# A change to a kernel

A Trainium2 kernel in Tile for eight cores. Each change is traced through the code before it is run; then its result is given, and at the end why.

## The inputs

From the reference program:

~~~python
kernel_name = 'mk_hybrid_d1_jaxref_r8_706317'
~~~

The reference program's inputs, by name, type and shape, before any split over the cores:

~~~text
L0_attn_a_hidden_states: bfloat16 [8, 256, 256]
L0_attn_a_wq: bfloat16 [256, 256]
L0_attn_a_wk: bfloat16 [256, 256]
L0_attn_a_wv: bfloat16 [256, 256]
L0_attn_a_wo: bfloat16 [256, 256]
L0_attn_a_bern_u: bfloat16 [1, 16]
L0_attn_b_wq: bfloat16 [256, 3072]
L0_attn_b_wkv_a: bfloat16 [256, 128]
L0_attn_b_wkv_b: bfloat16 [64, 4096]
L0_attn_b_wo: bfloat16 [2048, 256]
L0_attn_b_kv_norm_scale: bfloat16 [64]
L0_ffn_W_gate: bfloat16 [16, 256]
L0_ffn_W_qkv: bfloat16 [768, 256]
~~~

## The kernel

This version passes the check below. Parts that the changes do not touch are left out, as marked.

~~~python
import ml_dtypes
import numpy as np
from concourse import mybir
F32 = mybir.dt.float32
BF = mybir.dt.bfloat16
H = mybir.dt.float16
U32 = mybir.dt.uint32
ALU = mybir.AluOpType
AX = mybir.AxisListType
AF = mybir.ActivationFunctionType
ALL = ("core_a", "core_b", "hbm")
NEG = -1.0e30
NMM, NSC, NW = 3, 4, 28
def input_shard_spec():
    return {
        "L0_attn_a_hidden_states": (ALL, None, None),
        "L0_attn_b_wq": (None, ALL),
        "L0_attn_b_wkv_b": (None, ALL),
        "L0_attn_b_wo": (ALL, None),
    }
def _consts():
    p = np.arange(128)
# ... lines 23 to 28 left out
    m16 = np.zeros((128, 2, 16), np.float32)
    for hg in range(2):
        m16[p, hg, hg * 8 + p // 16] = 1
    parts["m16"] = m16.reshape(128, 32)
    blkm = np.zeros((128, 256), np.float32)
# ... lines 34 to 36 left out
    rk = np.zeros((128, 128), np.float32)
# ... lines 38 to 64 left out
def kernel(tc, ins, outs):
# ... lines 66 to 73 left out
    with tc.sbuf_pool(name="cst", bufs=1) as cp, tc.sbuf_pool(name="wrk", bufs=2) as wp_, tc.psum_pool(name="ps", bufs=1) as pp:
        lane = [0]
        class Lane:
            def tile(self, shape, dt, name, bufs=2):
                return wp_.tile(shape, dt, name=f"{name}_{lane[0]}", bufs=bufs)
        wp = Lane()
        def ps_mm(dt=F32):
            return pp.tile([128, 512 if dt == F32 else 1024], dt, name="mm", tag="mm", bufs=NMM)
        def ps_sc(dt=F32):
            return pp.tile([128, 512 if dt == F32 else 1024], dt, name="sc", tag="sc", bufs=NSC)
        def ps_o():
            return pp.tile([128, 512], F32, name="po", tag="po", bufs=1)
        mm = nc.tensor.matmul
        V, S, G, T = nc.vector, nc.scalar, nc.gpsimd, nc.tensor
        cb = cp.tile([128, blob.shape[1]], BF, name="cb")
        def C(name):
            o, n = offs[name]
            return cb[:, o:o + n]
        x0 = cp.tile([128, 2, 256], BF, name="x0")
        nc.sync.dma_start(out=x0[:], in_=xin[0].rearrange("(t p) d -> p t d", p=128))
        wraw = {}
        def load_w(name, eng):
            w = ins[name]
            r = w.shape[0] // 128
            t = cp.tile([128, r, 256], BF, name="raw_" + name)
            eng.dma_start(out=t[:], in_=w.rearrange("(t p) d -> p t d", p=128))
            wraw[name] = t
        io = offs["ident"][1]
        nc.scalar.dma_start(out=cb[:, 0:io], in_=cdram[:, 0:io])
        load_w("L0_attn_a_wk", nc.sync)
        load_w("L0_attn_a_wq", nc.scalar)
        neghalf = cp.tile([128, 1], F32, name="neghalf")
        G.memset(neghalf[:], -0.5)
        dumpow = cp.tile([128, 1], F32, name="dumpow")
        wz = cp.tile([128, 256], BF, name="wz")
        V.memset(wz[:], 0.0)
        dummy = cp.tile([128, 1], F32, name="dummy")
        S.activation(out=dummy[:], in_=wz[:, 0:1], func=AF.Exp)
        G.tensor_tensor(out=dumpow[:], in0=dummy[:], in1=neghalf[:], op=ALU.pow)
        tabA = cp.tile([128, 2, 256], F32, name="tabA")
        nc.sync.dma_start(out=tabA[:], in_=tdram[:].rearrange("p (a b) -> p a b", a=2))
        nc.sync.dma_start(out=cb[:, io:n1], in_=cdram[:, io:n1])
        load_w("L0_attn_a_wv", nc.sync)
        vbe = C("vbe").rearrange("p (a b c) -> p a b c", a=4, b=4)
        wqb = cp.tile([128, 2, 384], BF, name="wqb")
        nc.sync.dma_start(out=wqb[:], in_=ins["L0_attn_b_wq"].rearrange("(t p) d -> p t d", p=128))
        wkvb = cp.tile([64, 512], BF, name="wkvb")
        nc.sync.dma_start(out=wkvb[:], in_=ins["L0_attn_b_wkv_b"][:])
        wob = cp.tile([128, 2, 256], BF, name="wob")
        nc.sync.dma_start(out=wob[:], in_=ins["L0_attn_b_wo"].rearrange("(t p) d -> p t d", p=128))
        bu = cp.tile([16, 1], BF, name="bu")
        nc.sync.dma_start(out=bu[:], in_=ins["L0_attn_a_bern_u"].rearrange("o h -> h o"), allow_slow_non_contiguous=True)
        load_w("L0_attn_a_wo", nc.sync)
        load_w("L0_ffn_W_qkv", nc.sync)
        nc.sync.dma_start(out=cb[:, n1:], in_=cdram[:, n1:])
        wg_raw = cp.tile([16, 256], BF, name="wg_raw")
        nc.sync.dma_start(out=wg_raw[:], in_=ins["L0_ffn_W_gate"][:])
        wkvx = cp.tile([128, 2, 192], BF, name="wkvx")
        nc.sync.dma_start(out=wkvx[:, :, 0:128], in_=ins["L0_attn_b_wkv_a"].rearrange("(t p) d -> p t d", p=128))
        scl = cp.tile([128, 64], BF, name="scl")
        nc.sync.dma_start(out=scl[:], in_=ins["L0_attn_b_kv_norm_scale"][:].rearrange("(o d) -> o d", o=1).to_broadcast([128, 64]))
        tabB = cp.tile([128, 3, 256], H, name="tabB")
        nc.sync.dma_start(out=tabB[:], in_=tbdram[:].rearrange("p (a b) -> p a b", a=3))
        ident = C("ident")
        ident32 = cp.tile([128, 128], F32, name="ident32")
        V.tensor_copy(out=ident32[:], in_=ident)
        ident16 = cp.tile([128, 128], H, name="ident16")
        V.tensor_copy(out=ident16[:], in_=ident)
        ident16 = ident16[:]
        def rsqrt(var_ap, eps, scale=None):
            ve = wp.tile([128, 1], F32, name="ve")
            if scale is None:
                V.tensor_scalar(out=ve[:], in0=var_ap, scalar1=eps, scalar2=None, op0=ALU.add)
            else:
                V.tensor_scalar(out=ve[:], in0=var_ap, scalar1=scale, scalar2=eps, op0=ALU.mult, op1=ALU.add)
            rs = wp.tile([128, 1], F32, name="rs", bufs=4)
            G.tensor_tensor(out=rs[:], in0=ve[:], in1=neghalf[:], op=ALU.pow)
            return rs
        def ln_t(x_ap, hi, lo=None, clamp=False):
            st = wp.tile([128, 6], F32, name="bst")
            V.bn_stats(out=st[:], in_=x_ap)
            mv = wp.tile([128, 2], F32, name="bmv")
            V.bn_aggr(out=mv[:], in_=st[:])
            rs = rsqrt(mv[:, 1:2], 1e-5)
            dt = H if lo is None else F32
            h = wp.tile([128, 256], dt, name="hln" if lo is None else "hln32")
            V.tensor_scalar(out=h[:], in0=x_ap, scalar1=mv[:, 0:1], scalar2=rs[:], op0=ALU.subtract, op1=ALU.mult)
            if clamp:
                V.tensor_scalar(out=h[:], in0=h[:], scalar1=-10000.0, scalar2=10000.0, op0=ALU.max, op1=ALU.min)
            tp = ps_mm(dt)
            for i in range(2):
                T.transpose(tp[:, i * 128:i * 128 + 128], h[:, i * 128:i * 128 + 128], ident16 if lo is None else ident32[:])
            src = tp[:, 0:256].rearrange("p (a b) -> p a b", a=2)
            if lo is None:
                V.tensor_copy(out=hi, in_=src)
            else:
                S.copy(out=hi, in_=src)
                V.tensor_tensor(out=lo, in0=src, in1=hi, op=ALU.subtract)
        def transpose_w(raw, nrow, dst, eng):
            for half in range(2):
                for r0 in range(0, nrow, 4):
                    n = min(4, nrow - r0)
                    tp = ps_mm(BF)
                    for r in range(n):
                        T.transpose(tp[:, r * 128:r * 128 + 128], raw[:, r0 + r, half * 128:half * 128 + 128], ident)
                    if eng == "v":
                        V.tensor_copy(out=dst[:, half, r0 * 128:(r0 + n) * 128], in_=tp[:, 0:n * 128])
                    else:
                        S.copy(out=dst[:, half, r0 * 128:(r0 + n) * 128], in_=tp[:, 0:n * 128])
        def rot_cols(dst, src, n, d2, eng):
            s4 = src.rearrange("p a (n d) -> p a n d", n=n)
            d4 = dst.rearrange("p a (n d) -> p a n d", n=n)
            eng.tensor_scalar(out=d4[:, :, :, 0:d2], in0=s4[:, :, :, d2:2 * d2], scalar1=-1.0, scalar2=None, op0=ALU.mult)
            eng.tensor_copy(out=d4[:, :, :, d2:2 * d2], in_=s4[:, :, :, 0:d2])
        wps = ps_o()
        for _ in range(NW):
            mm(wps[:, 0:256], lhsT=wz[:, 0:128], rhs=wz[:], start=True, stop=True)
        hT = cp.tile([128, 2, 256], H, name="hTa")
        hTl = cp.tile([128, 2, 256], H, name="hTal")
        wqT = cp.tile([128, 2, 256], BF, name="wqT")
        wqR = cp.tile([128, 2, 256], BF, name="wqR")
        wkT = cp.tile([128, 2, 256], BF, name="wkT")
        wkR = cp.tile([128, 2, 256], BF, name="wkR")
        wvT = cp.tile([128, 2, 256], BF, name="wvT")
        for t in range(2):
            lane[0] = t
            ln_t(x0[:, t, :], hT[:, :, t * 128:t * 128 + 128], hTl[:, :, t * 128:t * 128 + 128], clamp=True)
        vbd = cp.tile([128, 256], H, name="vbd")
        G.memset(vbd[:], 0.0)
        va_m = cp.tile([128, 16, 17], H, name="va_m")
        va_l = cp.tile([128, 16, 17], H, name="va_l")
        G.memset(va_m[:, :, 16:17], 1.0)
        G.memset(va_l[:, :, 16:17], 0.0)
        vbdl = cp.tile([128, 256], H, name="vbdl")
        G.memset(vbdl[:], 0.0)
        m8t = cp.tile([128, 8, 160], BF, name="m8t")
        G.tensor_copy(out=m8t[:], in_=C("mask8")[:, :, None].to_broadcast([128, 8, 160]))
        m8 = m8t[:]
        lane[0] = 0
        transpose_w(wraw["L0_attn_a_wk"], 2, wkT, "s")
        rot_cols(wkR[:], wkT[:], 16, 8, V)
        lane[0] = 1
        transpose_w(wraw["L0_attn_a_wq"], 2, wqT, "s")
        rot_cols(wqR[:], wqT[:], 16, 8, V)
        lane[0] = 0
        transpose_w(wraw["L0_attn_a_wv"], 2, wvT, "s")
        kr = cp.tile([128, 2, 160], H, name="kr")
        krl = cp.tile([128, 2, 160], H, name="krl")
        qr = cp.tile([128, 2, 256], H, name="qr")
        qrl = cp.tile([128, 2, 256], H, name="qrl")
        kbd = cp.tile([128, 2, 8, 160], H, name="kbd")
        kbe = cp.tile([128, 2, 8, 32], H, name="kbe")
        kbdl = cp.tile([128, 2, 8, 160], H, name="kbdl")
        kbel = cp.tile([128, 2, 8, 32], H, name="kbel")
        for hg in range(2):
            lane[0] = hg
            pk, pq = ps_sc(), ps_sc()
            for ps, ws in ((pk, (wkT, wkR)), (pq, (wqT, wqR))):
                for c, w in enumerate(ws):
                    for half in range(2):
                        for x in (hT, hTl):
                            mm(ps[:, c * 256:c * 256 + 256], lhsT=w[:, half, hg * 128:hg * 128 + 128], rhs=x[:, half, :], start=half == 0 and x is hT, stop=half == 1 and x is hTl)
            ka = wp.tile([128, 2, 160], F32, name="ka", bufs=1)
            qa = wp.tile([128, 2, 256], F32, name="qa", bufs=1)
            s3 = pk[:].rearrange("p (a b) -> p a b", a=2)
            for (a, b, c) in ((0, 128, 128), (128, 153, 0), (153, 160, 0)):
                V.tensor_tensor(out=ka[:, :, a:b], in0=s3[:, :, c:c + b - a], in1=tabA[:, :, c:c + b - a], op=ALU.mult)
            V.tensor_tensor(out=ka[:, 0], in0=ka[:, 0], in1=ka[:, 1], op=ALU.add)
            S.copy(out=kr[:, hg], in_=ka[:, 0])
            V.tensor_tensor(out=qa[:], in0=pq[:].rearrange("p (a b) -> p a b", a=2), in1=tabA[:], op=ALU.mult)
            V.tensor_tensor(out=kbd[:, hg], in0=kr[:, hg, None, :].to_broadcast([128, 8, 160]), in1=m8, op=ALU.mult)
            G.tensor_copy(out=kbe[:, hg], in_=kbd[:, hg, :, 128:160])
            V.tensor_tensor(out=qa[:, 0], in0=qa[:, 0], in1=qa[:, 1], op=ALU.add)
            S.copy(out=qr[:, hg], in_=qa[:, 0])
            (V if hg == 0 else G).tensor_tensor(out=krl[:, hg], in0=ka[:, 0], in1=kr[:, hg], op=ALU.subtract)
            (V if hg == 0 else G).tensor_tensor(out=kbdl[:, hg], in0=krl[:, hg, None, :].to_broadcast([128, 8, 160]), in1=m8, op=ALU.mult)
            G.tensor_copy(out=kbel[:, hg], in_=kbdl[:, hg, :, 128:160])
            G.tensor_tensor(out=qrl[:, hg], in0=qa[:, 0], in1=qr[:, hg], op=ALU.subtract)
        lane[0] = 0
        pv = ps_o()
        for half in range(2):
            for x in (hT, hTl):
                mm(pv[:, 0:256], lhsT=x[:, half, 128:256], rhs=wvT[:, half, :], start=half == 0 and x is hT, stop=False)
        hTe = cp.tile([128, 2, 2, 128], H, name="hTe")
        lane[0] = 1
        pe = ps_sc()
        for half in range(2):
            for i, x in enumerate((hT, hTl)):
                G.tensor_copy(out=hTe[:, i, half].rearrange("p (a b) -> p a b", a=4), in_=x[:, half, None, 0:32].to_broadcast([128, 4, 32]))
                mm(pe[:, 0:256], lhsT=hTe[:, i, half], rhs=wvT[:, half, :], start=half == 0 and i == 0, stop=half == 1 and i == 1)
        for half in range(2):
            for i, x in enumerate((hT, hTl)):
                mm(pe[0:16, 256:512], lhsT=x[:, half, 128:129].to_broadcast([128, 16]), rhs=wvT[:, half, :], start=half == 0 and i == 0, stop=half == 1 and i == 1)
        vb32 = wp.tile([128, 4, 4, 16], F32, name="vb32", bufs=1)
        vbh = cp.tile([128, 4, 4, 17], H, name="vbh")
        vbl = cp.tile([128, 4, 4, 17], H, name="vbl")
        V.tensor_tensor(out=vb32[:], in0=pe[:, 0:256].rearrange("p (a b c) -> p a b c", a=4, b=4), in1=vbe[:, :, :, 0:16], op=ALU.mult)
        G.tensor_copy(out=vbh[:, :, :, 16:17], in_=vbe[:, :, :, 16:17])
        G.memset(vbl[:, :, :, 16:17], 0.0)
        S.copy(out=vbh[:, :, :, 0:16], in_=vb32[:])
        V.tensor_tensor(out=vbl[:, :, :, 0:16], in0=vb32[:], in1=vbh[:, :, :, 0:16], op=ALU.subtract)
        q255 = cp.tile([128, 2, 2, 16], H, name="q255")
        for i, x in enumerate((qr, qrl)):
            V.tensor_tensor(out=q255[:, i], in0=x[:, :, 255:256].to_broadcast([128, 2, 16]), in1=C("m16").rearrange("p (a b) -> p a b", a=2), op=ALU.mult)
        p255 = ps_mm()
        for hg in range(2):
            mm(p255[0:16, 0:160], lhsT=q255[:, 0, hg, :], rhs=kr[:, hg, :], start=hg == 0, stop=False)
            mm(p255[0:16, 0:160], lhsT=q255[:, 1, hg, :], rhs=kr[:, hg, :], start=False, stop=False)
            mm(p255[0:16, 0:160], lhsT=q255[:, 0, hg, :], rhs=krl[:, hg, :], start=False, stop=hg == 1)
        nm255 = cp.tile([16, 1], F32, name="nm255")
        V.tensor_reduce(out=nm255[:], in_=p255[0:16, 0:153], axis=AX.X, op=ALU.max, negate=True)
        nb255 = cp.tile([16, 1], F32, name="nb255")
        V.tensor_scalar(out=nb255[:], in0=nm255[:], scalar1=0.25, scalar2=None, op0=ALU.mult)
        e255 = cp.tile([16, 160], F32, name="e255")
        z255 = cp.tile([16, 1], F32, name="z255")
        S.activation(out=e255[:, 0:153], in_=p255[0:16, 0:153], func=AF.Exp, bias=nb255[:], scale=0.25, accum_out=z255[:])
        sws = cp.tile([16, 4], F32, name="sws")
        V.reduce_sum(out=sws[:, 0:1], in_=e255[:, 1:128], axis=AX.X)
        V.tensor_scalar(out=sws[:, 1:2], in0=z255[:], scalar1=1e-6, scalar2=None, op0=ALU.mult)
        V.scalar_tensor_tensor(out=sws[:, 2:3], in0=sws[:, 0:1], scalar=1.0 / 127.0, in1=sws[:, 1:2], op0=ALU.mult, op1=ALU.add)
        V.reciprocal(out=sws[:, 3:4], in_=sws[:, 2:3])
        pb = cp.tile([16, 2], F32, name="pb")
        V.tensor_scalar(out=pb[:, 0:1], in0=e255[:, 0:1], scalar1=sws[:, 3:4], scalar2=1.0, op0=ALU.mult, op1=ALU.min)
        V.tensor_tensor(out=pb[:, 1:2], in0=pb[:, 0:1], in1=bu[:], op=ALU.is_gt)
        vb255 = wp.tile([16, 256], F32, name="vb255", bufs=1)
        V.scalar_tensor_tensor(out=vb255[:], in0=pe[0:16, 256:512], scalar=pb[:, 1:2], in1=C("blkm")[0:16, :], op0=ALU.mult, op1=ALU.mult)
        V.tensor_copy(out=vbd[0:16, :], in_=vb255[:])
        V.tensor_tensor(out=vbdl[0:16, :], in0=vb255[:], in1=vbd[0:16, :], op=ALU.subtract)
        mm(pv[:, 0:256], lhsT=C("rk"), rhs=vbd[:], start=False, stop=False)
        mm(pv[:, 0:256], lhsT=C("rk"), rhs=vbdl[:], start=False, stop=True)
        pv3 = pv[:, 0:256].rearrange("p (a b) -> p a b", a=16)
        S.copy(out=va_m[:, :, 0:16], in_=pv3)
        V.tensor_tensor(out=va_l[:, :, 0:16], in0=pv3, in1=va_m[:, :, 0:16], op=ALU.subtract)
        woT = cp.tile([128, 2, 256], BF, name="woT")
        x1 = [cp.tile([128, 256], F32, name=f"x1_{t}") for t in range(2)]
        def normalise(po, dt, name):
            o3 = po[:, 0:272].rearrange("p (a b) -> p a b", a=16)
            rec = wp.tile([128, 16], F32, name="rec")
            V.reciprocal(out=rec[:], in_=o3[:, :, 16])
            y = wp.tile([128, 256], dt, name=name)
            V.tensor_tensor(out=y[:].rearrange("p (a b) -> p a b", a=16), in0=o3[:, :, 0:16], in1=rec[:, :, None].to_broadcast([128, 16, 16]), op=ALU.mult)
            return y
        po_a = {}
        nmt_a = {}
        def a_nat(qt, hg):
            lane[0] = qt
            nm = wp.tile([128, 8], BF, name="nmA", bufs=3)
            qs = qr[:, hg, qt * 128:qt * 128 + 128]
            for a, b in ((0, 3), (3, 6), (6, 8)):
                sn = ps_sc()
                n = (b - a) * 153
                mm(sn[:, 0:n], lhsT=qs, rhs=kbd[:, hg, a:b, 0:153], start=True, stop=True)
                V.tensor_reduce(out=nm[:, a:b], in_=sn[:, 0:n].rearrange("p (a b) -> p a b", b=153), axis=AX.X, op=ALU.max, negate=True)
            nme = wp.tile([128, 8, 32], BF, name="nme")
            G.tensor_copy(out=nme[:], in_=nm[:, :, None].to_broadcast([128, 8, 32]))
            nmt_a[qt, hg] = nm, nme
        def a_att(qt, hg):
            lane[0] = qt
            if hg == 0:
                po_a[qt] = ps_o()
            po = po_a[qt]
            nm, nme = nmt_a[qt, hg]
            qs = qr[:, hg, qt * 128:qt * 128 + 128]
            ql = qrl[:, hg, qt * 128:qt * 128 + 128]
            pts = []
            for e in range(2):
                st = ps_sc()
                for i in range(4):
                    j = 4 * e + i
                    o = st[:, i * 128:i * 128 + 128]
                    mm(o, lhsT=kbd[:, hg, j, 0:128], rhs=qs, start=True, stop=False)
                    mm(o, lhsT=kbd[:, hg, j, 0:128], rhs=ql, start=False, stop=False)
                    mm(o, lhsT=kbdl[:, hg, j, 0:128], rhs=qs, start=False, stop=False)
                    mm(o, lhsT=nm[:, j:j + 1].to_broadcast([128, 128]), rhs=ident, start=False, stop=True)
                pt = wp.tile([128, 512], H, name="pt", bufs=5)
                S.activation(out=pt[:], in_=st[:], func=AF.Exp, scale=0.25)
                pts.append(pt)
            ste = ps_sc()
            for e in range(2):
                o = ste[:, e * 128:e * 128 + 128]
                ke = kbe[:, hg, 4 * e:4 * e + 4, :].rearrange("p a b -> p (a b)")
                mm(o, lhsT=ke, rhs=qs, start=True, stop=False)
                mm(o, lhsT=ke, rhs=ql, start=False, stop=False)
                mm(o, lhsT=kbel[:, hg, 4 * e:4 * e + 4, :].rearrange("p a b -> p (a b)"), rhs=qs, start=False, stop=False)
                mm(o, lhsT=nme[:, 4 * e:4 * e + 4, :].rearrange("p a b -> p (a b)"), rhs=ident, start=False, stop=True)
            pte = wp.tile([128, 256], H, name="pte", bufs=3)
            S.activation(out=pte[:], in_=ste[:, 0:256], func=AF.Exp, scale=0.25)
            for e in range(2):
                g = 2 * hg + e
                mm(po[:, g * 68:g * 68 + 68], lhsT=pte[:, e * 128:e * 128 + 128], rhs=vbh[:, g].rearrange("p a b -> p (a b)"), start=True, stop=False, skip_group_check=True)
                mm(po[:, g * 68:g * 68 + 68], lhsT=pte[:, e * 128:e * 128 + 128], rhs=vbl[:, g].rearrange("p a b -> p (a b)"), start=False, stop=False, skip_group_check=True)
                for i in range(4):
                    h = 8 * hg + 4 * e + i
                    mm(po[:, h * 17:h * 17 + 17], lhsT=pts[e][:, i * 128:i * 128 + 128], rhs=va_m[:, h, :], start=False, stop=False, skip_group_check=True)
                    mm(po[:, h * 17:h * 17 + 17], lhsT=pts[e][:, i * 128:i * 128 + 128], rhs=va_l[:, h, :], start=False, stop=i == 3, skip_group_check=True)
        def a_tail(qt):
            lane[0] = qt
            y = normalise(po_a[qt], F32, "ya")
            tp = ps_mm()
            for i in range(2):
                T.transpose(tp[:, i * 128:i * 128 + 128], y[:, i * 128:i * 128 + 128], ident32[:])
            yT = wp.tile([128, 256], H, name="yTa")
            yTl = wp.tile([128, 256], H, name="yTal")
            S.copy(out=yT[:], in_=tp[:, 0:256])
            V.tensor_tensor(out=yTl[:], in0=tp[:, 0:256], in1=yT[:], op=ALU.subtract)
            pw = ps_mm()
            for i in range(2):
                mm(pw[:, 0:256], lhsT=yT[:, i * 128:i * 128 + 128], rhs=woT[:, i, :], start=i == 0, stop=False)
                mm(pw[:, 0:256], lhsT=yTl[:, i * 128:i * 128 + 128], rhs=woT[:, i, :], start=False, stop=i == 1)
            V.tensor_tensor(out=x1[qt][:], in0=pw[:, 0:256], in1=x0[:, qt, :], op=ALU.add)
        wfT = cp.tile([128, 2, 512], BF, name="wfT")
        wq8 = cp.tile([128, 2, 256], BF, name="wq8")
        wgT = cp.tile([128, 2, 16], BF, name="wgT")
        gp = cp.tile([128, 1024], H, name="gp")
        gall = cp.tile([128, 8, 1024], H, name="gall")
        def prep_gather():
            wqn = cp.tile([128, 2, 256], BF, name="wqn")
            for h in range(2):
                tp = ps_mm(BF)
                for half in range(2):
                    T.transpose(tp[:, half * 128:half * 128 + 128], wqb[:, half, h * 192:h * 192 + 128], ident)
                S.copy(out=wqn[:, h, :], in_=tp[:, 0:256])
            wkn = cp.tile([128, 4, 64], BF, name="wkn")
            tp = ps_mm(BF)
            for i in range(4):
                T.transpose(tp[:, i * 64:i * 64 + 64], wkvb[0:64, i * 128:i * 128 + 128], ident[0:64, 0:64])
            S.copy(out=wkn[:].rearrange("p a b -> p (a b)"), in_=tp[:, 0:256])
            wvz = cp.tile([128, 2, 128], BF, name="wvz")
            G.memset(wvz[:], 0.0)
            G.tensor_copy(out=wvz[:, 0, 0:64], in_=wkn[:, 1, :])
            G.tensor_copy(out=wvz[:, 1, 64:128], in_=wkn[:, 3, :])
            pa = ps_mm()
            for half in range(2):
                for h in range(2):
                    c = half * 128 + (1 - h) * 64
                    mm(pa[:, c:c + 64], lhsT=wqn[:, h, half * 128:half * 128 + 128], rhs=wkn[:, 2 * h, :], start=True, stop=True)
            for h in range(2):
                mm(pa[:, 256:512], lhsT=wvz[:, h, :], rhs=wob[:, h, :], start=h == 0, stop=h == 1)
            S.copy(out=gp[:, 0:256], in_=pa[:, 0:256])
            S.copy(out=gp[:, 768:1024], in_=pa[:, 256:512])
            w4 = wqb[:].rearrange("p a (n d) -> p a n d", n=2)
            pe4 = gp[:, 256:512].rearrange("p (a n d) -> p a n d", a=2, n=2)
            ro4 = gp[:, 512:768].rearrange("p (a n d) -> p a n d", a=2, n=2)
            for half in range(2):
                G.tensor_copy(out=pe4[:, half], in_=w4[:, half, :, 128:192])
                G.tensor_copy(out=ro4[:, half, :, 32:64], in_=w4[:, half, :, 128:160])
                G.tensor_scalar(out=ro4[:, half, :, 0:32], in0=w4[:, half, :, 160:192], scalar1=-1.0, scalar2=None, op0=ALU.mult)
            with tc.collective(replica_groups=[list(range(8))], shared_outs=[gall[:]], sems=1) as cc:
                (recv,) = cc.sems
                n = cc.remote_dma_broadcast_einops(gall[:], gp[:], remote_sem=recv, repeat="R p f -> S p R f")
                cc.wait_inc(recv, 16, acquire=[gall[:]])
            G.tensor_scalar(out=wkvx[:, :, 128:160], in0=wkvx[:, :, 96:128], scalar1=-1.0, scalar2=None, op0=ALU.mult)
            G.tensor_copy(out=wkvx[:, :, 160:192], in_=wkvx[:, :, 64:96])
        lane[0] = 1
        prep_gather()
        transpose_w(wraw["L0_attn_a_wo"], 2, woT, "s")
        for half in range(2):
            tp = ps_mm(BF)
            for r in range(2):
                T.transpose(tp[:, r * 128:r * 128 + 128], wraw["L0_ffn_W_qkv"][:, r, half * 128:half * 128 + 128], ident)
            S.copy(out=wq8[:, half, :], in_=tp[:, 0:256])
        transpose_w(wraw["L0_ffn_W_qkv"][:, 2:6, :], 4, wfT, "s")
        tpg = ps_mm(BF)
        for half in range(2):
            T.transpose(tpg[:, half * 16:half * 16 + 16], wg_raw[0:16, half * 128:half * 128 + 128], ident[0:16, 0:16])
        S.copy(out=wgT[:].rearrange("p a b -> p (a b)"), in_=tpg[:, 0:32])
        cneg = C("cneg")
        cn4 = cneg[:, None, :].to_broadcast([128, 4, 128])
        cn2 = cneg[:, None, :].to_broadcast([128, 2, 128])
        def row_max(t, lhs, rhs, per_head, nm_out):
            n, k = (4, 128) if t == 0 else (2, 256)
            for i0 in range(0, 4, n):
                sn = ps_sc()
                if per_head:
                    for i in range(n):
                        mm(sn[:, i * k:i * k + k], lhsT=lhs(i0 + i), rhs=rhs(i0 + i, 1), start=i == 0, stop=False, skip_group_check=True)
                else:
                    mm(sn[:], lhsT=lhs(i0), rhs=rhs(i0, n), start=True, stop=False, skip_group_check=True)
                s3 = sn[:].rearrange("p (a b) -> p a b", a=n)
                mm(s3[:, :, k - 128:k], lhsT=ident, rhs=cn4 if n == 4 else cn2, start=False, stop=True, skip_group_check=True)
                V.tensor_reduce(out=nm_out(i0, n), in_=s3, axis=AX.X, op=ALU.max, negate=True)
        cnT4 = C("cnegT")[:, None, :].to_broadcast([128, 4, 128])
        def exp_t(st, scale):
            pt = wp.tile([128, 512], H, name="pt", bufs=5)
            S.activation(out=pt[:], in_=st[:], func=AF.Exp, scale=scale)
            return pt
        nmp = [cp.tile([128, 4, 32], H, name=f"nmp{t}") for t in range(2)]
        for t in range(2):
            G.memset(nmp[t][:], 0.0)
        def make_ffn(tag):
            kf = cp.tile([128, 4, 256], H, name="kf" + tag)
            nc.sync.dma_start(out=kf[:], in_=kfdram[:].rearrange("p (a b) -> p a b", a=4))
            va = [cp.tile([128, 17], H, name=f"vf{tag}{t}") for t in range(2)]
# ... lines 467 to 469 left out
            def pre(t, xt):
                lane[0] = t
                hf = wp.tile([128, 2, 128], H, name="hf")
                hfl = wp.tile([128, 2, 128], H, name="hfl")
# ... lines 474 to 485 left out
                mx8 = wp.tile([128, 8], F32, name="mx8")
                V.max(out=mx8[:], in_=lg)
                ix8 = wp.tile([128, 8], U32, name="ix8")
                V.max_index(out=ix8[:], in_max=mx8[:], in_values=lg)
                ixf = wp.tile([128, 1], F32, name="ixf")
                V.tensor_copy(out=ixf[:], in_=ix8[:, 0:1])
                ind = wp.tile([128, 256], BF, name="ind")
                V.tensor_scalar(out=ind[:], in0=C("irep"), scalar1=ixf[:], scalar2=None, op0=ALU.is_equal)
                tpi = ps_mm(BF)
                for i in range(2):
                    T.transpose(tpi[:, i * 128:i * 128 + 128], ind[:, i * 128:i * 128 + 128], ident)
                indT = wp.tile([128, 256], BF, name="indT")
                S.copy(out=indT[:], in_=tpi[:, 0:256])
                sel = wp.tile([128, 2, 256], H, name="sel")
                V.tensor_tensor(out=sel[:], in0=pkv[:].rearrange("p (a b) -> p a b", a=2), in1=indT[:, None, :].to_broadcast([128, 2, 256]), op=ALU.mult)
                pq = ps_mm()
                for hg in range(2):
                    for half in range(2):
                        for x in terms:
                            mm(pq[:, hg * 128:hg * 128 + 128], lhsT=wq8[:, half, hg * 128:hg * 128 + 128], rhs=x[:, half, :], start=half == 0 and x is hf, stop=half == 1 and x is terms[-1])
                q4 = wp.tile([128, 2, 2, 128], H, name="q4")
                G.memset(q4[64:128].rearrange("p a b c -> p (a b c)"), 0.0)
                p2 = pq[:, 0:256].rearrange("p (a b) -> p a b", a=2)
                S.copy(out=q4[0:64, :, 0, :], in_=p2[0:64])
                S.copy(out=q4[0:64, :, 1, :], in_=p2[64:128])
                q4 = q4[:].rearrange("p a b c -> p (a b) c")
                pk = ps_mm()
                for hg in range(2):
                    mm(pk[:, 0:128], lhsT=C("msum4"), rhs=sel[:, 0, hg * 128:hg * 128 + 128], start=hg == 0, stop=hg == 1)
                for hg in range(2):
                    mm(pk[:, 128:144], lhsT=sel[:, 1, hg * 128:hg * 128 + 128], rhs=C("msum4")[:, 0:16], start=hg == 0, stop=hg == 1)
                kre = wp.tile([64, 128], H, name="kre")
                S.copy(out=kre[:], in_=pk[0:64, 0:128])
                V.tensor_tensor(out=kf[0:64, :, t * 128:t * 128 + 128], in0=kre[:, None, :].to_broadcast([64, 4, 128]), in1=C("kfm")[0:64].rearrange("p (a b) -> p a b", a=4), op=ALU.mult)
                nmx = wp.tile([128, 1], F32, name="nmx")
                V.tensor_scalar(out=nmx[:], in0=mx8[:, 0:1], scalar1=-1.0, scalar2=None, op0=ALU.mult)
                eg = wp.tile([128, 16], F32, name="eg")
                sg = wp.tile([128, 1], F32, name="sg")
                S.activation(out=eg[:], in_=lg, func=AF.Exp, bias=nmx[:], accum_out=sg[:])
                t1 = wp.tile([128, 1], F32, name="t1")
                V.reciprocal(out=t1[:], in_=sg[:])
                S.activation(out=va[t][:, 0:16], in_=pk[:, 128:144], func=AF.Copy, scale=t1[:])
                state[t] = q4
            def att(t, xt, xo):
                lane[0] = t
                q4 = state[t]
                def nat(g0):
                    for g in (g0, g0 + 1):
                        row_max(t, lambda i: q4[:, g, :], lambda i, n: kf[:, i:i + n, 0:128 * (t + 1)], False, lambda i, n: nmp[t][:, g, i:i + n])
                    tpm = ps_sc()
                    for g in (g0, g0 + 1):
                        mm(tpm[64:96, g * 128:g * 128 + 128], lhsT=nmp[t][:, g, :], rhs=ident16, start=True, stop=True)
                    S.copy(out=q4[64:96, g0:g0 + 2, :].rearrange("p a b -> p (a b)"), in_=tpm[64:96, g0 * 128:g0 * 128 + 256])
                def attend(g0):
                    for j0 in (0, 2):
                        pts = []
# ... lines 542 to 562 left out
        x2 = [cp.tile([128, 256], F32, name=f"x2_{t}") for t in range(2)]
        x3 = [cp.tile([128, 256], F32, name=f"x3_{t}") for t in range(2)]
        fin = [cp.tile([128, 256], BF, name=f"fin_{t}") for t in range(2)]
        kTb = cp.tile([128, 2, 256], H, name="kTb")
        knat = [cp.tile([128, 193], H, name=f"knat{t}") for t in range(2)]
        for t in range(2):
            G.memset(knat[t][:, 192:193], 1.0)
        SB = 192.0 ** -0.5
        bstate = {}
        def bpre(t, xt):
            lane[0] = t
            hb = wp.tile([128, 2, 128], H, name="hb")
# ... lines 575 to 578 left out
            sq = wp.tile([128, 64], F32, name="sq")
            ss = wp.tile([128, 1], F32, name="ss")
# ... lines 581 to 585 left out
            tmp = wp.tile([128, 128], F32, name="tmpk")
# ... lines 587 to 592 left out
            qe = wp.tile([128, 8, 128], H, name="qe", bufs=1)
            qo = wp.tile([128, 8, 128], H, name="qo", bufs=1)
            ctx = [None, None]
            ts = slice(t * 128, t * 128 + 128)
            for p0 in (0, 4):
# ... lines 598 to 603 left out
                pes = wp.tile([128, 4, 128], H, name="pes")
                ros = wp.tile([128, 4, 128], H, name="ros")
# ... lines 606 to 615 left out
        def batt(t, xt, xo):
            lane[0] = t
            qe, qo = bstate[t]
            cT = wp.tile([128, 8, 128], H, name="cT", bufs=1)
            k, n = 128 * (t + 1), 4 if t == 0 else 2
            cxs = {}
            def nat(p0, e):
                qq = (qe, qo)[e]
                pn = wp.tile([128, 4, k], H, name="pn")
                nm = wp.tile([128, 4], F32, name="nmB", bufs=4)
# ... lines 626 to 634 left out
            def attend(p0, e, pn):
# ... lines 636 to 639 left out
                ptb = wp.tile([128, 4, k], H, name="ptb")
# ... lines 641 to 646 left out
                rec = wp.tile([128, 4], F32, name="recb")
                V.reciprocal(out=rec[:], in_=o3[:, :, 64])
                if e == 0:
                    cxs[p0] = wp.tile([128, 4, 2, 64], H, name="cx")
# ... lines 651 to 659 left out
            for u, nxt in zip(units, units[1:] + [None]):
# ... lines 661 to 663 left out
                attend(*u, cur)
            pacc = ps_sc()
            for p in range(8):
                mm(pacc[:, 0:256], lhsT=cT[:, p, :], rhs=gall[:, p, 768:1024], start=p == 0, stop=p == 7)
            V.tensor_tensor(out=xo, in0=pacc[:, 0:256], in1=xt[:], op=ALU.add)
        f2pre, f2att = make_ffn("b")
        every = [cp.tile([128, 8, 256], BF, name=f"every{t}") for t in range(2)]
        def emit(t):
            with tc.collective(replica_groups=[list(range(8))], shared_outs=[every[t][:]], sems=1) as cc:
                (recv,) = cc.sems
                cc.remote_dma_broadcast_einops(every[t][:], fin[t][:], remote_sem=recv, repeat="R p f -> S p R f")
                cc.wait_inc(recv, 16, acquire=[every[t][:]])
            o = out[:, t * 128:t * 128 + 128, :].rearrange("b p d -> p b d")
            nc.sync.dma_start(out=o[0:64], in_=every[t][0:64])
            nc.scalar.dma_start(out=o[64:128], in_=every[t][64:128])
        a_nat(0, 0)
        a_att(0, 0)
        a_nat(0, 1)
        a_att(0, 1)
        a_nat(1, 0)
        a_tail(0)
        f1pre(0, x1[0])
        a_att(1, 0)
        a_nat(1, 1)
        a_att(1, 1)
        a_tail(1)
# ... lines 690 to 703 left out
~~~

## The check

Each version is built for the chip and then run in the instruction-level simulator with its race detector on. The run must end, and the outputs must be finite and agree with the reference within bounds. A version can fail by a data race, a semaphore race, a deadlock, NaN or inf, wrong values, a read of memory that it has not written, or a refusal by the build. The simulator fills memory that was never written with NaN and refuses most reads of bytes that still belong to an earlier tile. Tile gives a tile its slot at its first write; tiles of one tag take their slots in the order in which the code first writes them, while other ready work may be reordered; a deadlock over slots is found when the kernel is built.

## Change 1, to the kernel above

~~~diff
--- before.py
+++ after.py
@@ -104,12 +104,16 @@
         load_w("L0_attn_a_wq", nc.scalar)
         neghalf = cp.tile([128, 1], F32, name="neghalf")
         G.memset(neghalf[:], -0.5)
-        dumpow = cp.tile([128, 1], F32, name="dumpow")
+        dumpow = cp.tile([128, 2], F32, name="dumpow")
+        G.memset(dumpow[:, 0:1], 1.0)
+        G.tensor_tensor(out=dumpow[:, 1:2], in0=dumpow[:, 0:1], in1=neghalf[:], op=ALU.pow)
         wz = cp.tile([128, 256], BF, name="wz")
         V.memset(wz[:], 0.0)
         dummy = cp.tile([128, 1], F32, name="dummy")
         S.activation(out=dummy[:], in_=wz[:, 0:1], func=AF.Exp)
-        G.tensor_tensor(out=dumpow[:], in0=dummy[:], in1=neghalf[:], op=ALU.pow)
+        q4s = [cp.tile([128, 2, 2, 128], H, name=f"q4s{t}") for t in range(4)]
+        for t in range(4):
+            V.memset(q4s[t][64:128].rearrange("p a b c -> p (a b c)"), 0.0)
         tabA = cp.tile([128, 2, 256], F32, name="tabA")
         nc.sync.dma_start(out=tabA[:], in_=tdram[:].rearrange("p (a b) -> p a b", a=2))
         nc.sync.dma_start(out=cb[:, io:n1], in_=cdram[:, io:n1])
@@ -136,10 +140,8 @@
         nc.sync.dma_start(out=tabB[:], in_=tbdram[:].rearrange("p (a b) -> p a b", a=3))
         ident = C("ident")
         ident32 = cp.tile([128, 128], F32, name="ident32")
-        V.tensor_copy(out=ident32[:], in_=ident)
+        S.copy(out=ident32[:], in_=ident)
         ident16 = cp.tile([128, 128], H, name="ident16")
-        V.tensor_copy(out=ident16[:], in_=ident)
-        ident16 = ident16[:]
         def rsqrt(var_ap, eps, scale=None):
             ve = wp.tile([128, 1], F32, name="ve")
             if scale is None:
@@ -169,11 +171,11 @@
             else:
                 S.copy(out=hi, in_=src)
                 V.tensor_tensor(out=lo, in0=src, in1=hi, op=ALU.subtract)
-        def transpose_w(raw, nrow, dst, eng):
+        def transpose_w(raw, nrow, dst, eng, ps=ps_mm):
             for half in range(2):
                 for r0 in range(0, nrow, 4):
                     n = min(4, nrow - r0)
-                    tp = ps_mm(BF)
+                    tp = ps(BF)
                     for r in range(n):
                         T.transpose(tp[:, r * 128:r * 128 + 128], raw[:, r0 + r, half * 128:half * 128 + 128], ident)
                     if eng == "v":
@@ -195,9 +197,17 @@
         wkT = cp.tile([128, 2, 256], BF, name="wkT")
         wkR = cp.tile([128, 2, 256], BF, name="wkR")
         wvT = cp.tile([128, 2, 256], BF, name="wvT")
+        lane[0] = 0
+        transpose_w(wraw["L0_attn_a_wk"], 2, wkT, "s", ps_sc)
+        rot_cols(wkR[:], wkT[:], 16, 8, V)
+        lane[0] = 1
+        transpose_w(wraw["L0_attn_a_wq"], 2, wqT, "s", ps_sc)
+        rot_cols(wqR[:], wqT[:], 16, 8, V)
         for t in range(2):
             lane[0] = t
             ln_t(x0[:, t, :], hT[:, :, t * 128:t * 128 + 128], hTl[:, :, t * 128:t * 128 + 128], clamp=True)
+        G.tensor_copy(out=ident16[:], in_=ident)
+        ident16 = ident16[:]
         vbd = cp.tile([128, 256], H, name="vbd")
         G.memset(vbd[:], 0.0)
         va_m = cp.tile([128, 16, 17], H, name="va_m")
@@ -209,13 +219,6 @@
         m8t = cp.tile([128, 8, 160], BF, name="m8t")
         G.tensor_copy(out=m8t[:], in_=C("mask8")[:, :, None].to_broadcast([128, 8, 160]))
         m8 = m8t[:]
-        lane[0] = 0
-        transpose_w(wraw["L0_attn_a_wk"], 2, wkT, "s")
-        rot_cols(wkR[:], wkT[:], 16, 8, V)
-        lane[0] = 1
-        transpose_w(wraw["L0_attn_a_wq"], 2, wqT, "s")
-        rot_cols(wqR[:], wqT[:], 16, 8, V)
-        lane[0] = 0
         transpose_w(wraw["L0_attn_a_wv"], 2, wvT, "s")
         kr = cp.tile([128, 2, 160], H, name="kr")
         krl = cp.tile([128, 2, 160], H, name="krl")
@@ -225,7 +228,7 @@
         kbe = cp.tile([128, 2, 8, 32], H, name="kbe")
         kbdl = cp.tile([128, 2, 8, 160], H, name="kbdl")
         kbel = cp.tile([128, 2, 8, 32], H, name="kbel")
-        for hg in range(2):
+        def a_proj(hg):
             lane[0] = hg
             pk, pq = ps_sc(), ps_sc()
             for ps, ws in ((pk, (wkT, wkR)), (pq, (wqT, wqR))):
@@ -245,65 +248,66 @@
             G.tensor_copy(out=kbe[:, hg], in_=kbd[:, hg, :, 128:160])
             V.tensor_tensor(out=qa[:, 0], in0=qa[:, 0], in1=qa[:, 1], op=ALU.add)
             S.copy(out=qr[:, hg], in_=qa[:, 0])
+            G.tensor_tensor(out=qrl[:, hg], in0=qa[:, 0], in1=qr[:, hg], op=ALU.subtract)
             (V if hg == 0 else G).tensor_tensor(out=krl[:, hg], in0=ka[:, 0], in1=kr[:, hg], op=ALU.subtract)
             (V if hg == 0 else G).tensor_tensor(out=kbdl[:, hg], in0=krl[:, hg, None, :].to_broadcast([128, 8, 160]), in1=m8, op=ALU.mult)
             G.tensor_copy(out=kbel[:, hg], in_=kbdl[:, hg, :, 128:160])
-            G.tensor_tensor(out=qrl[:, hg], in0=qa[:, 0], in1=qr[:, hg], op=ALU.subtract)
-        lane[0] = 0
-        pv = ps_o()
-        for half in range(2):
-            for x in (hT, hTl):
-                mm(pv[:, 0:256], lhsT=x[:, half, 128:256], rhs=wvT[:, half, :], start=half == 0 and x is hT, stop=False)
-        hTe = cp.tile([128, 2, 2, 128], H, name="hTe")
-        lane[0] = 1
-        pe = ps_sc()
-        for half in range(2):
-            for i, x in enumerate((hT, hTl)):
-                G.tensor_copy(out=hTe[:, i, half].rearrange("p (a b) -> p a b", a=4), in_=x[:, half, None, 0:32].to_broadcast([128, 4, 32]))
-                mm(pe[:, 0:256], lhsT=hTe[:, i, half], rhs=wvT[:, half, :], start=half == 0 and i == 0, stop=half == 1 and i == 1)
-        for half in range(2):
-            for i, x in enumerate((hT, hTl)):
-                mm(pe[0:16, 256:512], lhsT=x[:, half, 128:129].to_broadcast([128, 16]), rhs=wvT[:, half, :], start=half == 0 and i == 0, stop=half == 1 and i == 1)
-        vb32 = wp.tile([128, 4, 4, 16], F32, name="vb32", bufs=1)
         vbh = cp.tile([128, 4, 4, 17], H, name="vbh")
         vbl = cp.tile([128, 4, 4, 17], H, name="vbl")
-        V.tensor_tensor(out=vb32[:], in0=pe[:, 0:256].rearrange("p (a b c) -> p a b c", a=4, b=4), in1=vbe[:, :, :, 0:16], op=ALU.mult)
-        G.tensor_copy(out=vbh[:, :, :, 16:17], in_=vbe[:, :, :, 16:17])
-        G.memset(vbl[:, :, :, 16:17], 0.0)
-        S.copy(out=vbh[:, :, :, 0:16], in_=vb32[:])
-        V.tensor_tensor(out=vbl[:, :, :, 0:16], in0=vb32[:], in1=vbh[:, :, :, 0:16], op=ALU.subtract)
-        q255 = cp.tile([128, 2, 2, 16], H, name="q255")
-        for i, x in enumerate((qr, qrl)):
-            V.tensor_tensor(out=q255[:, i], in0=x[:, :, 255:256].to_broadcast([128, 2, 16]), in1=C("m16").rearrange("p (a b) -> p a b", a=2), op=ALU.mult)
-        p255 = ps_mm()
-        for hg in range(2):
-            mm(p255[0:16, 0:160], lhsT=q255[:, 0, hg, :], rhs=kr[:, hg, :], start=hg == 0, stop=False)
-            mm(p255[0:16, 0:160], lhsT=q255[:, 1, hg, :], rhs=kr[:, hg, :], start=False, stop=False)
-            mm(p255[0:16, 0:160], lhsT=q255[:, 0, hg, :], rhs=krl[:, hg, :], start=False, stop=hg == 1)
-        nm255 = cp.tile([16, 1], F32, name="nm255")
-        V.tensor_reduce(out=nm255[:], in_=p255[0:16, 0:153], axis=AX.X, op=ALU.max, negate=True)
-        nb255 = cp.tile([16, 1], F32, name="nb255")
-        V.tensor_scalar(out=nb255[:], in0=nm255[:], scalar1=0.25, scalar2=None, op0=ALU.mult)
-        e255 = cp.tile([16, 160], F32, name="e255")
-        z255 = cp.tile([16, 1], F32, name="z255")
-        S.activation(out=e255[:, 0:153], in_=p255[0:16, 0:153], func=AF.Exp, bias=nb255[:], scale=0.25, accum_out=z255[:])
-        sws = cp.tile([16, 4], F32, name="sws")
-        V.reduce_sum(out=sws[:, 0:1], in_=e255[:, 1:128], axis=AX.X)
-        V.tensor_scalar(out=sws[:, 1:2], in0=z255[:], scalar1=1e-6, scalar2=None, op0=ALU.mult)
-        V.scalar_tensor_tensor(out=sws[:, 2:3], in0=sws[:, 0:1], scalar=1.0 / 127.0, in1=sws[:, 1:2], op0=ALU.mult, op1=ALU.add)
-        V.reciprocal(out=sws[:, 3:4], in_=sws[:, 2:3])
-        pb = cp.tile([16, 2], F32, name="pb")
-        V.tensor_scalar(out=pb[:, 0:1], in0=e255[:, 0:1], scalar1=sws[:, 3:4], scalar2=1.0, op0=ALU.mult, op1=ALU.min)
-        V.tensor_tensor(out=pb[:, 1:2], in0=pb[:, 0:1], in1=bu[:], op=ALU.is_gt)
-        vb255 = wp.tile([16, 256], F32, name="vb255", bufs=1)
-        V.scalar_tensor_tensor(out=vb255[:], in0=pe[0:16, 256:512], scalar=pb[:, 1:2], in1=C("blkm")[0:16, :], op0=ALU.mult, op1=ALU.mult)
-        V.tensor_copy(out=vbd[0:16, :], in_=vb255[:])
-        V.tensor_tensor(out=vbdl[0:16, :], in0=vb255[:], in1=vbd[0:16, :], op=ALU.subtract)
-        mm(pv[:, 0:256], lhsT=C("rk"), rhs=vbd[:], start=False, stop=False)
-        mm(pv[:, 0:256], lhsT=C("rk"), rhs=vbdl[:], start=False, stop=True)
-        pv3 = pv[:, 0:256].rearrange("p (a b) -> p a b", a=16)
-        S.copy(out=va_m[:, :, 0:16], in_=pv3)
-        V.tensor_tensor(out=va_l[:, :, 0:16], in0=pv3, in1=va_m[:, :, 0:16], op=ALU.subtract)
+        def a_values():
+            lane[0] = 0
+            pv = ps_o()
+            for half in range(2):
+                for x in (hT, hTl):
+                    mm(pv[:, 0:256], lhsT=x[:, half, 128:256], rhs=wvT[:, half, :], start=half == 0 and x is hT, stop=False)
+            hTe = cp.tile([128, 2, 2, 128], H, name="hTe")
+            lane[0] = 1
+            pe = ps_sc()
+            for half in range(2):
+                for i, x in enumerate((hT, hTl)):
+                    G.tensor_copy(out=hTe[:, i, half].rearrange("p (a b) -> p a b", a=4), in_=x[:, half, None, 0:32].to_broadcast([128, 4, 32]))
+                    mm(pe[:, 0:256], lhsT=hTe[:, i, half], rhs=wvT[:, half, :], start=half == 0 and i == 0, stop=half == 1 and i == 1)
+            for half in range(2):
+                for i, x in enumerate((hT, hTl)):
+                    mm(pe[0:16, 256:512], lhsT=x[:, half, 128:129].to_broadcast([128, 16]), rhs=wvT[:, half, :], start=half == 0 and i == 0, stop=half == 1 and i == 1)
+            vb32 = wp.tile([128, 4, 4, 16], F32, name="vb32", bufs=1)
+            V.tensor_tensor(out=vb32[:], in0=pe[:, 0:256].rearrange("p (a b c) -> p a b c", a=4, b=4), in1=vbe[:, :, :, 0:16], op=ALU.mult)
+            G.tensor_copy(out=vbh[:, :, :, 16:17], in_=vbe[:, :, :, 16:17])
+            G.memset(vbl[:, :, :, 16:17], 0.0)
+            S.copy(out=vbh[:, :, :, 0:16], in_=vb32[:])
+            V.tensor_tensor(out=vbl[:, :, :, 0:16], in0=vb32[:], in1=vbh[:, :, :, 0:16], op=ALU.subtract)
+            q255 = cp.tile([128, 2, 2, 16], H, name="q255")
+            for i, x in enumerate((qr, qrl)):
+                V.tensor_tensor(out=q255[:, i], in0=x[:, :, 255:256].to_broadcast([128, 2, 16]), in1=C("m16").rearrange("p (a b) -> p a b", a=2), op=ALU.mult)
+            p255 = ps_mm()
+            for hg in range(2):
+                mm(p255[0:16, 0:160], lhsT=q255[:, 0, hg, :], rhs=kr[:, hg, :], start=hg == 0, stop=False)
+                mm(p255[0:16, 0:160], lhsT=q255[:, 1, hg, :], rhs=kr[:, hg, :], start=False, stop=False)
+                mm(p255[0:16, 0:160], lhsT=q255[:, 0, hg, :], rhs=krl[:, hg, :], start=False, stop=hg == 1)
+            nm255 = cp.tile([16, 1], F32, name="nm255")
+            V.tensor_reduce(out=nm255[:], in_=p255[0:16, 0:153], axis=AX.X, op=ALU.max, negate=True)
+            nb255 = cp.tile([16, 1], F32, name="nb255")
+            V.tensor_scalar(out=nb255[:], in0=nm255[:], scalar1=0.25, scalar2=None, op0=ALU.mult)
+            e255 = cp.tile([16, 160], F32, name="e255")
+            z255 = cp.tile([16, 1], F32, name="z255")
+            S.activation(out=e255[:, 0:153], in_=p255[0:16, 0:153], func=AF.Exp, bias=nb255[:], scale=0.25, accum_out=z255[:])
+            sws = cp.tile([16, 4], F32, name="sws")
+            V.reduce_sum(out=sws[:, 0:1], in_=e255[:, 1:128], axis=AX.X)
+            V.tensor_scalar(out=sws[:, 1:2], in0=z255[:], scalar1=1e-6, scalar2=None, op0=ALU.mult)
+            V.scalar_tensor_tensor(out=sws[:, 2:3], in0=sws[:, 0:1], scalar=1.0 / 127.0, in1=sws[:, 1:2], op0=ALU.mult, op1=ALU.add)
+            V.reciprocal(out=sws[:, 3:4], in_=sws[:, 2:3])
+            pb = cp.tile([16, 2], F32, name="pb")
+            V.tensor_scalar(out=pb[:, 0:1], in0=e255[:, 0:1], scalar1=sws[:, 3:4], scalar2=1.0, op0=ALU.mult, op1=ALU.min)
+            V.tensor_tensor(out=pb[:, 1:2], in0=pb[:, 0:1], in1=bu[:], op=ALU.is_gt)
+            vb255 = wp.tile([16, 256], F32, name="vb255", bufs=1)
+            V.scalar_tensor_tensor(out=vb255[:], in0=pe[0:16, 256:512], scalar=pb[:, 1:2], in1=C("blkm")[0:16, :], op0=ALU.mult, op1=ALU.mult)
+            V.tensor_copy(out=vbd[0:16, :], in_=vb255[:])
+            V.tensor_tensor(out=vbdl[0:16, :], in0=vb255[:], in1=vbd[0:16, :], op=ALU.subtract)
+            mm(pv[:, 0:256], lhsT=C("rk"), rhs=vbd[:], start=False, stop=False)
+            mm(pv[:, 0:256], lhsT=C("rk"), rhs=vbdl[:], start=False, stop=True)
+            pv3 = pv[:, 0:256].rearrange("p (a b) -> p a b", a=16)
+            S.copy(out=va_m[:, :, 0:16], in_=pv3)
+            V.tensor_tensor(out=va_l[:, :, 0:16], in0=pv3, in1=va_m[:, :, 0:16], op=ALU.subtract)
         woT = cp.tile([128, 2, 256], BF, name="woT")
         x1 = [cp.tile([128, 256], F32, name=f"x1_{t}") for t in range(2)]
         def normalise(po, dt, name):
@@ -424,19 +428,20 @@
                 cc.wait_inc(recv, 16, acquire=[gall[:]])
             G.tensor_scalar(out=wkvx[:, :, 128:160], in0=wkvx[:, :, 96:128], scalar1=-1.0, scalar2=None, op0=ALU.mult)
             G.tensor_copy(out=wkvx[:, :, 160:192], in_=wkvx[:, :, 64:96])
-        lane[0] = 1
-        prep_gather()
-        transpose_w(wraw["L0_attn_a_wo"], 2, woT, "s")
-        for half in range(2):
-            tp = ps_mm(BF)
-            for r in range(2):
-                T.transpose(tp[:, r * 128:r * 128 + 128], wraw["L0_ffn_W_qkv"][:, r, half * 128:half * 128 + 128], ident)
-            S.copy(out=wq8[:, half, :], in_=tp[:, 0:256])
-        transpose_w(wraw["L0_ffn_W_qkv"][:, 2:6, :], 4, wfT, "s")
-        tpg = ps_mm(BF)
-        for half in range(2):
-            T.transpose(tpg[:, half * 16:half * 16 + 16], wg_raw[0:16, half * 128:half * 128 + 128], ident[0:16, 0:16])
-        S.copy(out=wgT[:].rearrange("p a b -> p (a b)"), in_=tpg[:, 0:32])
+        def a_out_weights():
+            transpose_w(wraw["L0_attn_a_wo"], 2, woT, "s")
+        def f_weights():
+            lane[0] = 1
+            for half in range(2):
+                tp = ps_mm(BF)
+                for r in range(2):
+                    T.transpose(tp[:, r * 128:r * 128 + 128], wraw["L0_ffn_W_qkv"][:, r, half * 128:half * 128 + 128], ident)
+                S.copy(out=wq8[:, half, :], in_=tp[:, 0:256])
+            transpose_w(wraw["L0_ffn_W_qkv"][:, 2:6, :], 4, wfT, "s")
+            tpg = ps_mm(BF)
+            for half in range(2):
+                T.transpose(tpg[:, half * 16:half * 16 + 16], wg_raw[0:16, half * 128:half * 128 + 128], ident[0:16, 0:16])
+            S.copy(out=wgT[:].rearrange("p a b -> p (a b)"), in_=tpg[:, 0:32])
         cneg = C("cneg")
         cn4 = cneg[:, None, :].to_broadcast([128, 4, 128])
         cn2 = cneg[:, None, :].to_broadcast([128, 2, 128])
@@ -503,8 +508,7 @@
                     for half in range(2):
                         for x in terms:
                             mm(pq[:, hg * 128:hg * 128 + 128], lhsT=wq8[:, half, hg * 128:hg * 128 + 128], rhs=x[:, half, :], start=half == 0 and x is hf, stop=half == 1 and x is terms[-1])
-                q4 = wp.tile([128, 2, 2, 128], H, name="q4")
-                G.memset(q4[64:128].rearrange("p a b c -> p (a b c)"), 0.0)
+                q4 = q4s[t + (2 if tag == "b" else 0)]
                 p2 = pq[:, 0:256].rearrange("p (a b) -> p a b", a=2)
                 S.copy(out=q4[0:64, :, 0, :], in_=p2[0:64])
                 S.copy(out=q4[0:64, :, 1, :], in_=p2[64:128])
@@ -676,10 +680,17 @@
             o = out[:, t * 128:t * 128 + 128, :].rearrange("b p d -> p b d")
             nc.sync.dma_start(out=o[0:64], in_=every[t][0:64])
             nc.scalar.dma_start(out=o[64:128], in_=every[t][64:128])
+        a_proj(0)
         a_nat(0, 0)
+        a_proj(1)
+        a_values()
+        a_nat(0, 1)
         a_att(0, 0)
-        a_nat(0, 1)
+        a_out_weights()
         a_att(0, 1)
+        f_weights()
+        lane[0] = 1
+        prep_gather()
         a_nat(1, 0)
         a_tail(0)
         f1pre(0, x1[0])
~~~

### Trace

1. The hunks in order.
 - Hunk 1: `dumpow` becomes [128, 2], and its pow reads its own column 0. `dummy` loses its reader. Four `q4s` tiles in `cp` get rows 64:128 zeroed by the Vector engine.
 - Hunk 2: `ident32` is written by `S.copy`. The `ident16` write leaves this spot.
 - Hunk 3: `transpose_w` takes a PSUM allocator `ps`.
 - Hunk 4: the wk and wq transposes and `rot_cols` come before `ln_t`, on tag `sc`. `ident16` is written by G after `ln_t`.
 - Hunk 5: their old place is removed, and a `lane[0] = 0` with them.
 - Hunks 6 and 7: the `hg` loop becomes `a_proj(hg)`, with `qrl` computed earlier. The value section becomes `a_values()`. `vbh` and `vbl` stay outside.
 - Hunk 8: the weight work becomes `a_out_weights` and `f_weights`, and the direct `prep_gather()` call is dropped.
 - Hunk 9: `q4` in `pre` becomes `q4s[t + (2 if tag == "b" else 0)]`.
 - Hunk 10: the tail calls these functions in a new order.

2. `dumpow`. `G.memset(dumpow[:, 0:1], 1.0)` writes column 0, then `G.tensor_tensor(out=dumpow[:, 1:2], in0=dumpow[:, 0:1], in1=neghalf[:], op=ALU.pow)` reads it. Both operands are SBUF fp32 columns, and `neghalf` is memset earlier. Is the same-engine read-after-write ordered? Tile tracks the dependency and emits the semaphore. The value 1.0 ** -0.5 is finite. `dummy` is still written by the Exp and simply has no reader, which was already the status of `dumpow`.

3. `q4s` contents. Each tile is [128, 2, 2, 128] fp16, 1024 bytes per partition. Rows 64:128 are zeroed once. In `pre`, `q4[0:64, :, 0, :]` and `q4[0:64, :, 1, :]` fill rows 0:64. In `att`, `nat` writes rows 64:96 for `g0:g0+2`. Could a second use find stale rows 64:96 where the old code had fresh zeros? The index is 0, 1 for the first FFN with t = 0, 1, and 2, 3 for tag "b", so each (FFN, t) has its own tile. The first FFN's tag is not printed, but it is likely not also "b", since names such as `"kf" + tag` suggest that the two differ. Rows 96:128 have no printed writer other than the memset and stay zero.

4. `q4s` legality and space. The memset covers 64 partitions from partition 64 with a Vector write to SBUF, which is legal. The old `q4` had two lanes with two buffers each, 4 × 1024 bytes, and the new set is 4 × 1024 bytes. `dumpow` grows by 4 bytes before padding, so no space question arises. In `pre`, `q4` is a local name bound to a tile before `q4[:].rearrange`, and `tag` is the argument of `make_ffn`.

5. `ident32` and `ident16`. `S.copy(out=ident32[:], in_=ident)` casts 0/1 from bf16 to fp32 exactly. `ident` comes from the `cb[:, 0:io]` DMA, traced earlier, so the dependency exists. Does anything read `ident16` before its new write? The two `ln_t` calls ahead of it pass `lo`, so `ident16 if lo is None else ident32[:]` takes `ident32`. Readers of `ident16` in printed code are `ln_t` without `lo` and the FFN `nat`, both reached only from the tail. The name is rebound to an AP before those run, and the closure reads the rebound value. The G copy is SBUF to SBUF, so the Trainium skill's PSUM page (GpSimd cannot touch PSUM) is not violated.

6. Early transposes on `sc`. `transpose_w(wraw["L0_attn_a_wk"], 2, wkT, "s", ps_sc)` makes one tile per half, `ps_sc(BF)` = [128, 1024] bf16 = 2048 bytes, one bank. Two for wk and two for wq take four slots, each freed after its `S.copy`. Inputs are `wraw` entries loaded at the top and `ident`. `wkT`, `wqT`, `wkR`, `wqR` are created just above. PSUM totals 3 + 4 + 1 = 8 banks, unchanged.

7. Scope of the new functions. `a_proj` assigns `pk`, `pq`, `ka`, `qa`, `s3` locally and reads `m8`, `hT`, `tabA`, `kr` and others from the enclosing scope. `a_values` keeps `pv`, `pe`, `vb32`, `q255`, `pv3` local. Later code uses `vbh`, `vbl`, `va_m`, `va_l`, all outside. In `a_proj`, `qrl` follows `qa[:, 0]` and `qr[:, hg]`, its only inputs, so moving it ahead of `krl` changes no value.

8. Readers against writers in the tail. `a_nat(0, 0)` runs after `a_proj(0)` and reads `qr[:, 0]` and `kbd[:, 0]`, both written there. `a_values` needs both groups of `qr`, `qrl`, `kr`, `krl` for `q255` and `p255`, and it follows `a_proj(1)`. `a_nat(0, 1)` needs group 1, ready. `a_att(0, 0)` needs `va_m`, `vbh`, `kbe`, `nmt_a[0, 0]`, all written earlier. `a_tail(0)` needs `woT`, written by `a_out_weights`. `f1pre` needs `wq8`, and `f_weights` writes `wq8`, `wfT`, `wgT` earlier.

9. Slots of `sc` by order of first write: 4 transposes, `pk`, `pq`, 3 `sn` of `a_nat(0, 0)`, `pk`, `pq`, `pe`, 3 `sn`, then `st`, `st`, `ste`. Can `pe` block others while held? Its last reader is `vb255`, which needs `pb`, which comes from `p255` on tag `mm` and from `bu` by DMA. Nothing in that chain waits for a later `sc` tile. The three `sn` can use the other slots, each freed by its reduce. No cycle forms.

10. Slots of `po`, with one buffer: `wps`, `pv`, `po_a[0]`, `po_a[1]`. `pv` is freed by `va_m` and `va_l` inside `a_values`, before `a_att(0, 0)` first writes `po_a[0]`. `po_a[0]` is freed by `normalise` in `a_tail(0)`, before `a_att(1, 0)`. Had `a_att(0, 0)` stood before `a_values`, it would have needed values not yet computed; the printed order avoids this.

11. Slots of `mm`: two `ln_t` tiles, two wv tiles, `p255`, two for woT, two for wq8, two for wfT, `tpg`, the gather tiles, then `a_tail`. Each is consumed before any need beyond three.

12. Work tiles with both `a_nat(0, *)` ahead of `a_att(0, 0)`. Lane 0 now holds `nmA` twice (3 buffers) and `nme` twice (2 buffers). Is a third `nme_0` written before the first is freed? Lane 0 has only hg = 0 and 1, so no. `pt` has 5 buffers per lane; two are made per `a_att`, and the po matmuls at its end release them. `ka` and `qa` have one buffer per lane and are used once per lane.

13. PSUM accumulation. `pv` opens with `start=half == 0 and x is hT` and continues with `start=False` to the `rk` matmuls. The `po` bank is used by no other tile meanwhile. `pe` completes columns 0:256 before the second start at 256:512. By the Trainium skill's PSUM page a start clears bits, not data, over the bank, so the finished first group survives.

14. The gather. `prep_gather()` moves after `f_weights`. Its inputs `wqb`, `wkvb`, `wob` are DMA loads with no later overwrite. Its outputs `gall` and `wkvx` serve `bpre` and `batt`. `batt` visibly reads `gall`, and parts of `bpre` are left out. Does any tail call before it read `gall`? Only a_* calls precede it, and none names it. Every core runs the same order, gather then the emits, so peers meet. `recv` is the collective's own semaphore, waited by `cc.wait_inc(recv, 16, acquire=[gall[:]])`, unchanged.

15. Weighing. No fault was found. The riskiest new access is the reuse-free `q4s` with a single early zeroing, closed by the index `t + (2 if tag == "b" else 0)`. Next is the one-buffer `po` tag, closed by `a_values()` preceding `a_att(0, 0)`. Parts of `_consts`, `make_ffn`, `pre`, `att`, `bpre`, `batt` are left out. The forecast is that the version passes.

Verdict before the run: it passes the check (chance of passing: 89 in 100).

### Result

The version passed the check.

## Why change 1 passed

A near version produced NaN or inf:

~~~text
concourse.bass_interp.WorkerFailure: Worker process crashed during simulation: 1 (exit code 1), 2 (exit code 1), 3 (exit code 1), 4 (exit code 1), 5 (exit code 1), 6 (exit code 1), 7 (exit code 1), 8 (exit code 1)
Worker 1 raised bass_rust.NonfiniteError: the PE array's copy of I-1928's weights has 235 nonfinite elements, 1.434326171875%
(The other workers' errors are in this exception's `raised`, and on stderr.)
~~~

From that version to this one:

~~~diff
--- before.py
+++ after.py
@@ -112,6 +112,6 @@
         dummy = cp.tile([128, 1], F32, name="dummy")
         S.activation(out=dummy[:], in_=wz[:, 0:1], func=AF.Exp)
-        q4s = [cp.tile([128, 2, 2, 128], H, name=f"q4s{t}") for t in range(2)]
-        for t in range(2):
+        q4s = [cp.tile([128, 2, 2, 128], H, name=f"q4s{t}") for t in range(4)]
+        for t in range(4):
             V.memset(q4s[t][64:128].rearrange("p a b c -> p (a b c)"), 0.0)
         tabA = cp.tile([128, 2, 256], F32, name="tabA")
@@ -509,5 +509,5 @@
                         for x in terms:
                             mm(pq[:, hg * 128:hg * 128 + 128], lhsT=wq8[:, half, hg * 128:hg * 128 + 128], rhs=x[:, half, :], start=half == 0 and x is hf, stop=half == 1 and x is terms[-1])
-                q4 = q4s[t]
+                q4 = q4s[t + (2 if tag == "b" else 0)]
                 p2 = pq[:, 0:256].rearrange("p (a b) -> p a b", a=2)
                 S.copy(out=q4[0:64, :, 0, :], in_=p2[0:64])
~~~

The riskiest edit replaces a per-call tile with persistent ones. Before, each `pre` made `q4` and ran `G.memset(q4[64:128]...)`; now rows 64:128 are zeroed once at the top. That is sound only if no tile serves two uses, because `att`'s `nat` writes rows 64:96 through `S.copy(out=q4[64:96, g0:g0 + 2, :]...)` with transposed, negated row maxima. The line that keeps this right is `q4 = q4s[t + (2 if tag == "b" else 0)]`: with four tiles, each FFN and each t has its own, so zeros stand in those rows until its own `nat` fills them.

The near version had two tiles and `q4 = q4s[t]`. The second FFN then got the first one's tile with its old negated maxima still in rows 64:96. `row_max` uses `q4[:, g, :]` as stationary operand against `kf`, whose rows beyond 64 are loaded from `kfdram`. The contents of `kfdram` are left out, but wherever those rows are not zero a stale offset joins the new scores and biases the maximum that the exponent subtracts. An overflow in exp or a later quotient would likely follow. The message names only nonfinite weights in the PE array's copy for I-1928 (235 elements), so the exact instruction where it began is not shown.

The rule comes from the code: a zero written once lasts only until the first rewrite of its own rows.

On a chip. No chip run of this version is shown, and a pass in the simulator leaves that open.

The trace in hindsight. The forecast was right. Step 3 decided it: it asked whether a second use would find stale rows 64:96 and closed that on the index, four separate tiles. The near version's failure confirms that this was the risk. Step 9's list, "4 transposes, `pk`, `pq`, 3 `sn` of `a_nat(0, 0)`, `pk`, `pq`, `pe`, 3 `sn`, then `st`, `st`, `ste`", recounts correctly. Step 14 is false where it says "Only a_* calls precede it": `f_weights()` also precedes `prep_gather()`, though it does not name `gall` either, so the conclusion stands. Step 14 is also loose in saying that `recv` is waited by `cc.wait_inc`: that call only declares the count, and this core's later accesses to `gall` wait for it. Step 11's "Each is consumed before any need beyond three" is asserted without a count; the pass settles it for the build and simulator. Step 3's claim about the first FFN's tag is inferred, since its `make_ffn` call is not printed.

To carry over. When a tile zeroed on every use becomes a persistent tile zeroed once, find every later write into the zeroed rows and check that each use which relies on zeros has its own tile.
